# A change to a kernel

A Trainium2 kernel in raw Bass. Each change is traced through the code before it is run; then its result is given, and at the end why.

## The inputs

From the reference program:

~~~python
kernel_name = 'mk_gnn_preln_d2_gnn_r32_7ff68d'
~~~

The reference program's inputs, by name, type and shape:

~~~text
x: float32 [256, 512]
src: int32 [4352]
dst: int32 [4352]
L0_gnn_W: float32 [512, 512]
L0_gnn_b: float32 [512]
L0_gnn_diffusion_weights: float32 [4]
L1_gnn_W1: float32 [512, 2048]
L1_gnn_b1: float32 [2048]
L1_gnn_W2: float32 [2048, 512]
L1_gnn_b2: float32 [512]
~~~

## The kernel

This version passes the check below. Parts that the changes do not touch are left out, as marked.

~~~python
from contextlib import ExitStack
import concourse.bass as bass
from concourse import mybir
F32 = mybir.dt.float32
F32R = mybir.dt.float32r
BF16 = mybir.dt.bfloat16
I32 = mybir.dt.int32
ALU = mybir.AluOpType
ACT = mybir.ActivationFunctionType
AX = mybir.AxisListType
P = 128
EPS = 1e-5
NORM_FLOOR = 1e-12
GROUP = 64
TINY = 1e-30
def gnn_block(nc, x, src, dst, w, b, dw, w1, b1, w2, b2, out):
    N, D = x.shape
    E = src.shape[0]
    H = w1.shape[1]
    NT = N // P
    DT = D // P
    HT = H // P
    ET = E // P
    NG = D // GROUP
    UNIT = DT * D
    UPM = H // D
    PER = D // P
    PAIRS = ET // 2
    assert ET % 2 == 0 and NT == 2
    ONEHOTS = 4
    GROUPS = [2] * ((PAIRS - 3) // 2) + [1] * (PAIRS - (PAIRS - 3) // 2 * 2)
    HALF = D // 2
    ZR = 3
    WARM_START = 18
    WARM_NORM = 24, 8
    UNITS = 1 + 2 * UPM
    RAW = 3
    SLOTS = UNITS - 2
    slot = [u if u < SLOTS else u - SLOTS for u in range(UNITS)]
    with ExitStack() as ctx:
        def sb(name, shape, dt=F32):
            return ctx.enter_context(nc.sbuf_tensor(name, shape, dt))
        def sem(name):
            return ctx.enter_context(nc.semaphore(name))
# ... lines 45 to 48 left out
        work = sb("work", [P, NT, D])
        temp = sb("temp", [P, NT, D])
        feat_hi = sb("feat_hi", [P, DT, N], F32R)
        feat_lo = sb("feat_lo", [P, DT, N], F32R)
        node_hi = sb("node_hi", [P, NT, D], F32R)
        node_lo = sb("node_lo", [P, NT, D], F32R)
# ... lines 55 to 59 left out
        m_t = sb("m_t", [P, NT, N], F32R)
        s_adj = sb("s_adj", [P, NT, N], F32R)
        poly_hi = sb("poly_hi", [P, NT, N], F32R)
        poly_lo = sb("poly_lo", [P, NT, N], F32R)
        b_hi = sb("b_hi", [P, NT, N], F32R)
        b_lo = sb("b_lo", [P, NT, N], F32R)
        column = sb("column", [P, N, 2], BF16)
        row = sb("row", [P, NT])
        ones_r = sb("ones_r", [P, P], F32R)
        eye = sb("eye", [P, NT, N])
        ident_b = sb("ident_b", [P, P], BF16)
        filler = ones_r[:].bitcast(BF16)
        wi_hi = sb("wi_hi", [P, 3, P], F32R)
        wi_lo = sb("wi_lo", [P, 3, P], F32R)
        edge_i = sb("edge_i", [P, 2, ET], I32)
        edge_b = sb("edge_b", [P, PAIRS, 2, 2], BF16)
        ready = sb("ready", [P, 1])
        diag_r = sb("diag_r", [P, NT, N], F32R)
        bias0 = temp[0:1, 0, :]
        bias0_hi = b_hi[0:1].rearrange("p t n -> p (t n)")
        bias0_lo = b_lo[0:1].rearrange("p t n -> p (t n)")
        deg_root_hi = diag_r[0:1, 0, :]
        deg_root_lo = s_adj[0:1, 0, :]
        bias2 = sb("bias2", [1, D])
        bias2_hi = poly_hi[0:1].rearrange("p t n -> p (t n)")
        bias2_lo = poly_lo[0:1].rearrange("p t n -> p (t n)")
        bias1_rows = sb("bias1_rows", [HT, P])
        bias1 = sb("bias1", [P, HT])
        dw_sb = sb("dw_sb", [P, 4])
# ... lines 89 to 97 left out
            sb(n, [P, NT]) for n in ("var_eps2", "rstd2", "scale2", "shift2"))
        row_sum = sb("row_sum", [P, NT])
        r_inv = sb("r_inv", [P, NT])
        r_w3, r_w3_lo = (sb(n, [P, NT]) for n in ("r_w3", "r_w3_lo"))
        r_w3_hi = sb("r_w3_hi", [P, NT], F32R)
        deg = sb("deg", [P, NT])
        dinv = sb("dinv", [P, NT])
        dinv_eye = work[:, 1, 0:N].rearrange("p (t n) -> p t n", n=P)
# ... lines 106 to 111 left out
        ps = [ctx.enter_context(nc.psum_tensor(f"bank{i}", [P, 512], F32)) for i in range(8)]
        ps_count = [ps[0], ps[1]]
        ps_h0t = [ps[2], ps[3]]
        ps_bias1 = ps[6][:, 0:HT]
        ps_q = [ps[4], ps[5]]
        ps_tr = [ps[6], ps[7]]
        ps_kp = [ps[2], ps[3]]
        ps_b = [ps[6], ps[7]]
        ps_deg = [ps[2][:, 384:386], ps[3][:, 384:386]]
        ps_dinv = ps[2][:, 0:N]
        ps_bq = [ps[0], ps[1]]
        ps_agg = [ps[0], ps[1], ps[2], ps[3]]
        ps_z = [ps[6], ps[7], ps[0]]
        V_PARTS = [(0, slice(0, D), ps[2]), (1, slice(0, HALF), ps[3]), (1, slice(HALF, D), ps[1])]
        ps_out = [ps[4], ps[5]]
        halves = [slice(k * HALF, (k + 1) * HALF) for k in range(2)]
        ps_deg_root = ps[5][0:1, 0:N]
        ident = eye[:, 0, 0:P]
        w_eye = temp[:, 1, 0:3 * P].rearrange("p (k n) -> p k n", n=P)
        edges_in, dw_in, bias0_in, bias1_in, bias2_in = (
            sem(n) for n in ("edges_in", "dw_in", "bias0_in", "bias1_in", "bias2_in"))
        x_in = [sem(f"x_in{t}") for t in range(NT)]
        unit_in = [sem(f"unit_in{u}") for u in range(UNITS)]
        stored = sem("stored")
        w_eye_done = sem("w_eye_done")
        iota_done, consts_done, rstd_done, dinv_done, rstd2_done, bias0_lo_done, bias2_lo_done = (
            sem(n) for n in ("iota_done", "consts_done", "rstd_done", "dinv_done", "rstd2_done", "bias0_lo_done",
                             "bias2_lo_done"))
# ... lines 140 to 143 left out
        table_ready = sem("table_ready")
        count_done = [sem(f"count_done{t}") for t in range(NT)]
        poly_hi_done = [sem(f"poly_hi_done{t}") for t in range(NT)]
        h0_done, bias0_hi_done, bias1_done, h0t_hi_done, wi_hi_done = (
            sem(n) for n in ("h0_done", "bias0_hi_done", "bias1_done", "h0t_hi_done", "wi_hi_done"))
        b_hi_done, q_hi_done, relu_done, dinv_row_done, deg_root_hi_done, bias2_hi_done = (
            sem(n) for n in ("b_hi_done", "q_hi_done", "relu_done", "dinv_row_done", "deg_root_hi_done",
                             "bias2_hi_done"))
# ... lines 152 to 154 left out
        ones_done, ident_done, m_t_done, r_hi_done, h1_norm_done = (
            sem(n) for n in ("ones_done", "ident_done", "m_t_done", "r_hi_done", "h1_norm_done"))
        eye_done, var_done, shift_done, onehot_done, h0t_lo_done, s_done, r_done = (
            sem(n) for n in ("eye_done", "var_done", "shift_done", "onehot_done", "h0t_lo_done", "s_done", "r_done"))
        wi_lo_done, poly_lo_done, b_lo_done, q_lo_done, deg_done, dinv_eye_done = (
            sem(n) for n in ("wi_lo_done", "poly_lo_done", "b_lo_done", "q_lo_done", "deg_done", "dinv_eye_done"))
        x1_done, var2_done, shift2_done, h1_lo_done, agg_done, diag_r_done = (
            sem(n) for n in ("x1_done", "var2_done", "shift2_done", "h1_lo_done", "agg_done", "diag_r_done"))
        z_hi_done, z_lo_done, v_lo_done, sum_done, scaled_done, deg_root_lo_done, dve_own = (
            sem(n) for n in ("z_hi_done", "z_lo_done", "v_lo_done", "sum_done", "scaled_done",
                             "deg_root_lo_done", "dve_own"))
        half_done = [sem(f"half_done{k}") for k in range(2)]
        agg_lo_done = sem("agg_lo_done")
        counted, h0t_ps_done, bias1_ps_done, tr_ps_done, kp_ps_done, b_ps_done, q_ps_done = (
            sem(n) for n in ("counted", "h0t_ps_done", "bias1_ps_done", "tr_ps_done", "kp_ps_done", "b_ps_done",
                             "q_ps_done"))
        deg_ps_done, dinv_ps_done, deg_root_ps_done, bq_ps_done, agg_ps_done, z_ps_done, z_used, v_ps_done, out_ps_done = (
            sem(n) for n in ("deg_ps_done", "dinv_ps_done", "deg_root_ps_done", "bq_ps_done", "agg_ps_done", "z_ps_done", "z_used",
# ... lines 173 to 178 left out
        def unit_dram(u):
            return w_rows if u == 0 else w1_rows[u - 1] if u <= UPM else w2_rows[u - 1 - UPM]
        def w_part(part, c):
            return part[:, slot[0], c, :]
        def w1_part(part, c, j):
            return part[:, slot[1 + j // PER], c, (j % PER) * P:(j % PER + 1) * P]
        def w2_part(part, j):
            return part[:, slot[1 + UPM + j // PER], j % PER, :]
        def work_feat(c):
            return work[:].rearrange("p t d -> p (t d)")[:, c * N:(c + 1) * N]
        def split_waits(eng, u, part_done):
            if u == UNITS - 2:
                eng.wait_ge(q_ps_done, NT)
            if u == UNITS - 1:
                eng.wait_ge(z_ps_done, PER)
        block = ctx.enter_context(nc.Block())
        @block.sync
        def _(sp):
# ... lines 197 to 199 left out
            for u in range(UNITS):
# ... lines 201 to 204 left out
                if u == RAW - 1:
                    sp.dma_start(bias1_rows[:], b1.rearrange("(j p) -> j p", p=P)).then_inc(bias1_in, 16)
                    sp.dma_start(bias2[:], b2.rearrange("(o k) -> o k", o=1)).then_inc(bias2_in, 16)
            for t in range(NT):
                for k, at in enumerate(halves):
                    sp.wait_ge(half_done[k], t + 1)
                    sp.dma_start(out_rows[t][:, at], work[:, t, at]).then_inc(stored, 16)
            sp.wait_ge(stored, 16 * NT * len(halves))
        @block.gpsimd
        def _(pool):
            nc.gpsimd.iota(column[:], [[1, N], [0, 2]], base=0, channel_multiplier=0,
                           allow_small_or_imprecise_dtypes=True).then_inc(iota_done, 1)
            nc.gpsimd.iota(row[:], [[P, NT]], base=0, channel_multiplier=1,
                           allow_small_or_imprecise_dtypes=True).then_inc(iota_done, 1)
            nc.gpsimd.memset(minus_half[:], -0.5).then_inc(consts_done, 1)
            nc.gpsimd.memset(tiny[:], TINY).then_inc(consts_done, 1)
            pool.wait_ge(dw_in, 16)
            pool.wait_ge(eye_done, NT)
            for k in range(3):
                nc.gpsimd.tensor_scalar(w_eye[:, k, :], ident, dw_sb[:, k:k + 1], 0.0, ALU.mult,
                                        ALU.add).then_inc(w_eye_done, 1)
            pool.wait_ge(bias0_hi_done, 1)
            nc.gpsimd.tensor_tensor(bias0_lo, bias0, bias0_hi.bitcast(F32),
                                    ALU.subtract).then_inc(bias0_lo_done, 1)
            pool.wait_ge(consts_done, 1)
            pool.wait_ge(var_done, 1)
            nc.gpsimd.tensor_tensor(rstd[:], var_eps[:], minus_half[:], ALU.pow).then_inc(rstd_done, 1)
            def split_lo(u, c):
                pool.wait_ge(hi_done[u], c + 1)
                split_waits(pool, u, lo_done)
                nc.gpsimd.tensor_tensor(wt_lo[:, slot[u], c, :], raw[:, u % RAW, c, :],
                                        wt_hi[:, slot[u], c, :].bitcast(F32), ALU.subtract).then_inc(lo_done[u], 1)
            pool.wait_ge(w_eye_done, 3)
            pool.wait_ge(wi_hi_done, 1)
            nc.gpsimd.tensor_tensor(wi_lo[:], w_eye, wi_hi[:].bitcast(F32), ALU.subtract).then_inc(wi_lo_done, 1)
            for c in range(DT):
                split_lo(0, c)
            for c in range(DT):
                split_lo(1, c)
            for c in range(DT):
                split_lo(2, c)
            pool.wait_ge(bias2_hi_done, 1)
            nc.gpsimd.tensor_tensor(bias2_lo, bias2[:], bias2_hi.bitcast(F32), ALU.subtract).then_inc(bias2_lo_done, 1)
            pool.wait_ge(deg_done, NT)
            nc.gpsimd.tensor_tensor(dinv[:], deg[:], minus_half[:], ALU.pow).then_inc(dinv_done, 1)
            pool.wait_ge(dinv_done, 1)
            nc.gpsimd.tensor_tensor(deg_root[:], deg[:], dinv[:], ALU.mult).then_inc(deg_root_done, 1)
            nc.gpsimd.tensor_scalar(floor_scale[:], dinv[:], 1.0 / NORM_FLOOR, 0.0, ALU.mult,
                                    ALU.add).then_inc(floor_scale_done, 1)
            for c in range(2):
                split_lo(3, c)
            pool.wait_ge(var2_done, 1)
            nc.gpsimd.tensor_tensor(rstd2[:], var_eps2[:], minus_half[:], ALU.pow).then_inc(rstd2_done, 1)
            for c in range(2, DT):
                split_lo(3, c)
            for c in range(2):
                split_lo(4, c)
# ... lines 262 to 268 left out
            for t in range(NT):
                pool.wait_ge(scaled_done, t + 1)
                nc.gpsimd.tensor_tensor(work[:, t, halves[0]], temp[:, t, halves[0]], x_sb[:, t, halves[0]],
                                        ALU.add).then_inc(half_done[0], 1)
        @block.scalar
        def _(act):
            act.dma_start(edge_i[:, 1, :], dst.rearrange("(p t) -> p t", t=ET)).then_inc(edges_in, 16)
            act.dma_start(dw_sb[:], dw.partition_broadcast(P)).then_inc(dw_in, 16)
            act.dma_start(bias0, b.rearrange("(o k) -> o k", o=1)).then_inc(bias0_in, 16)
            def split_hi(u, c):
                if c == 0:
                    act.wait_ge(unit_in[u], 16)
                    split_waits(act, u, hi_done)
                nc.scalar.activation(wt_hi[:, slot[u], c, :], raw[:, u % RAW, c, :], ACT.Copy).then_inc(hi_done[u], 1)
            act.wait_ge(ones_done, 1)
            nc.scalar.activation(ready[:], ones_r[:, 0:1].bitcast(F32), ACT.Sqrt).then_inc(table_ready, 1)
            act.wait_ge(bias0_in, 16)
            nc.scalar.activation(bias0_hi, bias0, ACT.Copy).then_inc(bias0_hi_done, 1)
            act.wait_ge(w_eye_done, 3)
            nc.scalar.activation(wi_hi[:], w_eye, ACT.Copy).then_inc(wi_hi_done, 1)
            act.wait_ge(shift_done, 1)
            for t in range(NT):
                nc.scalar.activation(work[:, t, :], x_sb[:, t, :], ACT.Relu, bias=shift[:, t:t + 1],
                                     scale=rstd[:, t:t + 1]).then_inc(h0_done, 1)
            for c in range(2):
                split_hi(0, c)
            for t in range(2):
                act.wait_ge(h0t_ps_done, t + 1)
                nc.scalar.activation(feat_hi[:, 2 * t:2 * t + 2, :], ps_h0t[t][:].rearrange("p (c n) -> p c n", n=N),
                                     ACT.Copy).then_inc(h0t_hi_done, 1)
                split_hi(0, 2 + t)
            for c in range(DT):
                split_hi(1, c)
            for c in range(2):
                split_hi(2, c)
            act.wait_ge(counted, PAIRS)
            nc.scalar.activation(count_b[:, 0, :], ps_count[0][:, 0:N], ACT.Copy).then_inc(count_done[0], 1)
            def q_hi(t):
                act.wait_ge(q_ps_done, t + 1)
                nc.scalar.activation(node_hi[:, t, :], ps_q[t][:], ACT.Copy).then_inc(q_hi_done, 1)
            act.wait_ge(r_hi_done, 1)
            nc.scalar.activation(poly_hi[:, 0, :], s_adj[:, 0, :].bitcast(F32), ACT.Copy,
                                 scale=r_w3_hi[:, 0:1].bitcast(F32)).then_inc(poly_hi_done[0], 1)
            q_hi(0)
            split_hi(2, 2)
            for t in range(NT):
                act.wait_ge(kp_ps_done, t + 1)
                nc.scalar.activation(poly_hi[:, t, :], ps_kp[t][:, 0:N], ACT.Copy,
                                     scale=r_inv[:, t:t + 1]).then_inc(poly_hi_done[t], 1)
            split_hi(2, 3)
            for t in range(NT):
                act.wait_ge(b_ps_done, t + 1)
                nc.scalar.activation(b_hi[:, t, :], ps_b[t][:, 0:N], ACT.Copy).then_inc(b_hi_done, 1)
            act.wait_ge(bias2_in, 16)
            nc.scalar.activation(bias2_hi, bias2[:], ACT.Copy).then_inc(bias2_hi_done, 1)
            q_hi(1)
            for c in range(2):
                split_hi(3, c)
            for t in range(NT):
                act.wait_ge(bq_ps_done, t + 1)
                nc.scalar.activation(temp[:, t, :], ps_bq[t][:], ACT.Relu, scale=r_inv[:, t:t + 1]).then_inc(relu_done, 1)
            act.wait_ge(dinv_ps_done, 1)
            nc.scalar.activation(dinv_row[:], ps_dinv, ACT.Copy).then_inc(dinv_row_done, 1)
            split_hi(3, 2)
            act.wait_ge(deg_root_ps_done, 1)
            nc.scalar.activation(deg_root_hi, ps_deg_root, ACT.Copy).then_inc(deg_root_hi_done, 1)
            act.wait_ge(bias1_ps_done, 1)
            nc.scalar.activation(bias1[:], ps_bias1, ACT.Copy).then_inc(bias1_done, 1)
            split_hi(3, 3)
            act.wait_ge(shift2_done, 1)
            nc.scalar.activation(node_hi[:, 0, :], x_sb[:, 0, :], ACT.Relu, bias=shift2[:, 0:1],
                                 scale=scale2[:, 0:1]).then_inc(h1_hi_done, 1)
            for t in range(1, NT):
                act.wait_ge(h1_norm_done, t)
                nc.scalar.activation(node_hi[:, t, :], temp[:, t, :], ACT.Relu).then_inc(h1_hi_done, 1)
            for c in range(2):
                split_hi(4, c)
# ... lines 346 to 379 left out
        def _(dve):
            own = [0]
            def mine(ins):
                own[0] += 1
                ins.then_inc(dve_own, 1)
                return own[0]
            def after(ins):
                dve.wait_ge(dve_own, mine(ins))
# ... lines 388 to 396 left out
            def onehot(g):
                q, n = sum(GROUPS[:g]), GROUPS[g]
                if q + n > ONEHOTS:
                    dve.wait_ge(counted, q + n - ONEHOTS)
                full = [P, 2 * n, N, 2]
                nc.vector.tensor_tensor(
                    onehots[:, q % ONEHOTS:q % ONEHOTS + n].rearrange("p q s v e -> p (q s) v e"),
                    edge_b[:, q:q + n].rearrange("p q s e -> p (q s) e").unsqueeze(2).broadcast_to(full),
                    column[:].unsqueeze(1).broadcast_to(full), ALU.is_equal).then_inc(onehot_done, n)
# ... lines 406 to 412 left out
            dve.wait_ge(dve_own, n_aggr)
            nc.vector.tensor_scalar(var_eps[:], mean_var[:, :, 1], EPS, None, ALU.add).then_inc(var_done, 1)
            onehot(1)
            dve.wait_ge(rstd_done, 1)
            nc.vector.scalar_tensor_tensor(out=shift[:], in0=mean_var[:, :, 0], scalar=-1.0, in1=rstd[:],
                                           op0=ALU.mult, op1=ALU.mult).then_inc(shift_done, 1)
            for g in range(2, len(GROUPS)):
                onehot(g)
            for k in range(2):
                dve.wait_ge(h0t_hi_done, k + 1)
                nc.vector.tensor_tensor(feat_lo[:, 2 * k:2 * k + 2, :], ps_h0t[k][:].rearrange("p (c n) -> p c n", n=N),
                                        feat_hi[:, 2 * k:2 * k + 2, :].bitcast(F32), ALU.subtract).then_inc(h0t_lo_done, 1)
            dve.wait_ge(counted, PAIRS)
            nc.vector.tensor_copy(count_b[:, 1, :], ps_count[1][:, 0:N]).then_inc(count_done[1], 1)
            for t in range(NT):
                dve.wait_ge(tr_ps_done, t + 1)
                nc.vector.scalar_tensor_tensor(out=s_adj[:, t, :], in0=ps_tr[t][:, 0:N], scalar=1.0,
                                               in1=eye[:, t, :], op0=ALU.min, op1=ALU.add,
                                               accum_out=row_sum[:, t:t + 1]).then_inc(s_done, 1)
            dve.wait_ge(s_done, NT)
            after(nc.vector.reciprocal(r_inv[:], row_sum[:]))
            nc.vector.tensor_scalar(r_w3_hi[:], r_inv[:], dw_sb[:, 3:4], None, ALU.mult).then_inc(r_hi_done, 1)
            n_w3 = mine(nc.vector.tensor_scalar(r_w3[:], r_inv[:], dw_sb[:, 3:4], None, ALU.mult))
            dve.wait_ge(r_hi_done, 1)
            nc.vector.tensor_scalar(poly_hi[:, 1, :], s_adj[:, 1, :].bitcast(F32), r_w3_hi[:, 1:2].bitcast(F32), None,
                                    ALU.mult).then_inc(poly_hi_done[1], 1)
            dve.wait_ge(dve_own, n_w3)
            after(nc.vector.tensor_tensor(r_w3_lo[:], r_w3[:], r_w3_hi[:].bitcast(F32), ALU.subtract))
            for t in range(NT):
                nc.vector.tensor_scalar(poly_lo[:, t, :], s_adj[:, t, :].bitcast(F32), r_w3_lo[:, t:t + 1], None,
                                        ALU.mult).then_inc(poly_lo_done, 1)
            for t in range(NT):
                nc.vector.tensor_scalar(diag_r[:, t, :], eye[:, t, :], row_sum[:, t:t + 1], None, ALU.mult).then_inc(diag_r_done, 1)
            def q_lo(t):
                dve.wait_ge(q_hi_done, t + 1)
                nc.vector.tensor_tensor(node_lo[:, t, :], ps_q[t][:], node_hi[:, t, :].bitcast(F32),
                                        ALU.subtract).then_inc(q_lo_done, 1)
            q_lo(0)
            for t in range(NT):
                dve.wait_ge(count_done[t], 1)
                nc.vector.tensor_tensor(m_t[:, t, :], ps_count[t][:, 0:N], eye[:, t, :], ALU.add).then_inc(m_t_done, 1)
            for t in range(NT):
                dve.wait_ge(poly_hi_done[t], 2)
                nc.vector.scalar_tensor_tensor(out=poly_lo[:, t, :], in0=ps_kp[t][:, 0:N], scalar=r_inv[:, t:t + 1],
                                               in1=poly_hi[:, t, :].bitcast(F32), op0=ALU.mult,
                                               op1=ALU.subtract).then_inc(poly_lo_done, 1)
            for t in range(NT):
                dve.wait_ge(b_hi_done, t + 1)
                nc.vector.tensor_tensor(b_lo[:, t, :], ps_b[t][:, 0:N], b_hi[:, t, :].bitcast(F32),
                                        ALU.subtract).then_inc(b_lo_done, 1)
            q_lo(1)
            for t in range(NT):
                dve.wait_ge(deg_ps_done, t + 1)
                nc.vector.tensor_copy(deg[:, t:t + 1], ps_deg[t][:, 0:1]).then_inc(deg_done, 1)
            for t in range(NT):
                dve.wait_ge(dinv_done, 1)
                nc.vector.tensor_scalar(dinv_eye[:, t, :], ident, dinv[:, t:t + 1], None, ALU.mult).then_inc(dinv_eye_done, 1)
            def x1(t):
                dve.wait_ge(relu_done, t + 1)
                nc.vector.tensor_tensor(x_sb[:, t, :], temp[:, t, :], x_sb[:, t, :], ALU.add).then_inc(x1_done, 1)
            def x1_stats(t):
                dve.wait_ge(x1_done, t + 1)
                return mine(nc.vector.bn_stats(stats2[:, t, :], x_sb[:, t, :]))
            def x1_norm(t):
                return nc.vector.tensor_scalar(temp[:, t, :], x_sb[:, t, :], mean_var2[:, t, 0:1],
                                               scale2[:, t:t + 1], ALU.subtract, ALU.mult)
            def h1_lo(t):
                dve.wait_ge(h1_hi_done, t + 1)
                for k in range(2):
                    at = slice(k * HALF, (k + 1) * HALF)
                    nc.vector.scalar_tensor_tensor(out=node_lo[:, t, at], in0=temp[:, t, at], scalar=0.0,
                                                   in1=node_hi[:, t, at].bitcast(F32), op0=ALU.max,
                                                   op1=ALU.subtract).then_inc(h1_lo_done, 1)
# ... lines 486 to 558 left out
        def _(pe):
            def product(bank, terms, done=None, start=True, stop=True, skip_group_check=False):
                for i, (stationary, moving) in enumerate(terms):
                    last = nc.tensor.matmul(bank, stationary, moving, start=start and i == 0,
                                            stop=stop and i == len(terms) - 1, skip_group_check=skip_group_check)
                if done is not None:
                    last.then_inc(done, 1)
            def q_terms(t):
                at = slice(t * P, (t + 1) * P)
                return ([(ones_r[0:1, :], bias0_hi), (ones_r[0:1, :], bias0_lo)]
                        + [(feat_hi[:, c, at], w_part(wt_hi, c)) for c in range(DT)]
                        + [(feat_hi[:, c, at], w_part(wt_lo, c)) for c in range(DT)]
                        + [(feat_lo[:, c, at], w_part(wt_hi, c)) for c in range(DT)])
            terms = [q_terms(t) for t in range(NT)]
            LAST = len(terms[0])
            def q_part(t, first, end):
                product(ps_q[t][:], terms[t][first:end], q_ps_done if end == LAST else None, start=first == 0,
                        stop=end == LAST)
            def keep_warm(bank, count):
                for _ in range(count):
                    nc.tensor.matmul(bank[:, 0:N], filler[:, 0:P], filler, start=True, stop=True)
            pe.wait_ge(ones_done, 1)
            keep_warm(ps_q[0], WARM_START)
            for q in range(PAIRS):
# ... lines 583 to 593 left out
                if q in (5, 7):
                    k = (q - 5) // 2
                    pe.wait_ge(h0_done, NT)
                    for c in (2 * k, 2 * k + 1):
                        for n in range(NT):
                            at = (c % 2) * N + n * P
                            last = nc.tensor.transpose(ps_h0t[k][:, at:at + P], work[:, n, c * P:(c + 1) * P], ident)
                    last.then_inc(h0t_ps_done, 1)
                if q in (11, 13):
                    k = (q - 11) // 2
                    pe.wait_ge(h0t_hi_done, k + 1)
                    pe.wait_ge(hi_done[0], 2 * k + 2)
                    q_part(0, 2 + 2 * k, 4 + 2 * k)
            q_part(1, 2, 4)
            for t in range(NT):
# ... lines 609 to 611 left out
                for s in range(NT):
                    pe.wait_ge(count_done[s], 1)
                    last = nc.tensor.matmul(ps_tr[t][:, s * P:(s + 1) * P], count_b[:, s, t * P:(t + 1) * P], ident_b[:],
                                            start=False, stop=s == NT - 1, skip_group_check=True)
                last.then_inc(tr_ps_done, 1)
            pe.wait_ge(lo_done[0], DT)
            q_part(0, 6, 10)
            pe.wait_ge(h0t_lo_done, 2)
            q_part(0, 10, LAST)
            def times_wi(banks, k, start):
                for m in range(NT):
                    for part in (wi_hi, wi_lo):
                        nc.tensor.matmul(banks[m][:, 0:N], part[:, k, :], s_adj[:, m, :], start=start and part is wi_hi,
                                         stop=False, skip_group_check=True)
            def times_poly(banks, before, done):
                for c in range(NT):
                    pe.wait_ge(poly_hi_done[c], before + 1)
                    pe.wait_ge(poly_lo_done, before * NT + c + 1)
                    for m in range(NT):
                        at = slice(m * P, (m + 1) * P)
                        for part in (poly_hi, poly_lo):
                            last = nc.tensor.matmul(banks[m][:, 0:N], s_adj[:, c, at], part[:, c, :], start=False,
                                                    stop=c == NT - 1 and part is poly_lo, skip_group_check=True)
                        if c == NT - 1:
                            last.then_inc(done, 1)
            pe.wait_ge(s_done, NT)
            pe.wait_ge(wi_lo_done, 1)
            times_wi(ps_kp, 2, True)
            times_wi(ps_b, 1, True)
            q_part(1, 4, 7)
            times_poly(ps_kp, 0, kp_ps_done)
            pe.wait_ge(diag_r_done, NT)
            for m in range(NT):
                for part in (wi_hi, wi_lo):
                    nc.tensor.matmul(ps_b[m][:, 0:N], part[:, 0, :], diag_r[:, m, :], start=False,
                                     stop=False, skip_group_check=True)
            q_part(1, 7, 10)
            times_poly(ps_b, 1, b_ps_done)
            q_part(1, 10, LAST)
            pe.wait_ge(m_t_done, NT)
            for t in range(NT):
                product(ps_deg[t], [(m_t[:, s, t * P:(t + 1) * P], ones_r[:, 0:2]) for s in range(NT)], deg_ps_done)
            for s in range(NT):
                pe.wait_ge(b_lo_done, s + 1)
                pe.wait_ge(q_lo_done, s + 1)
                for t in range(NT):
                    at = slice(t * P, (t + 1) * P)
                    product(ps_bq[t][:], [(l[:, s, at], r[:, s, :]) for l, r in
                                          ((b_hi, node_hi), (b_lo, node_hi), (b_hi, node_lo))],
                            bq_ps_done if s == NT - 1 else None, start=s == 0, stop=s == NT - 1)
            pe.wait_ge(dinv_eye_done, NT)
            for t in range(NT):
                last = nc.tensor.matmul(ps_dinv[:, t * P:(t + 1) * P], ones_r[:].bitcast(F32), dinv_eye[:, t, :],
                                        start=True, stop=True)
            last.then_inc(dinv_ps_done, 1)
            pe.wait_ge(deg_root_done, 1)
            for t in range(NT):
                last = nc.tensor.matmul(ps_deg_root[:, t * P:(t + 1) * P], deg_root[:, t:t + 1], ident, start=True,
                                        stop=True)
            last.then_inc(deg_root_ps_done, 1)
            pe.wait_ge(bias1_in, 16)
            nc.tensor.transpose(ps_bias1, bias1_rows[:], ident[0:HT, 0:HT]).then_inc(bias1_ps_done, 1)
            keep_warm(ps_z[1], WARM_NORM[0])
            pe.wait_ge(deg_root_lo_done, 1)
            pe.wait_ge(bias2_lo_done, 1)
            for k, cols in enumerate(halves):
                for t in range(NT):
# ... lines 679 to 691 left out
            def hidden_high(j, c):
                product(ps_z[j % ZR][:, 0:N], [(w1_part(part, c, j), feat_hi[:, c, :]) for part in (wt_hi, wt_lo)],
                        start=c == 0, stop=False)
            def hidden_low(j, c):
                product(ps_z[j % ZR][:, 0:N], [(w1_part(wt_hi, c, j), feat_lo[:, c, :])],
                        z_ps_done if c == DT - 1 else None, start=False, stop=c == DT - 1)
            def hidden(j):
                pe.wait_ge(lo_done[1 + j // PER], DT)
                pe.wait_ge(z_done, j - ZR + 1)
                for c in range(DT):
                    hidden_high(j, c)
                for c in range(DT):
                    hidden_low(j, c)
            def project(j, part, done=None):
                t, cols, bank = part
                pe.wait_ge(z_lo_done, j + 1)
                pe.wait_ge(lo_done[1 + UPM + j // PER], j % PER + 1)
                at = slice(t * P, (t + 1) * P)
                product(bank[:, 0:cols.stop - cols.start], [(l[:, j % ZR, at], w2_part(r, j)[:, cols])
                                     for l, r in ((z_hi, wt_hi), (z_lo, wt_hi), (z_hi, wt_lo))],
                        done, start=j == 0, stop=j == HT - 1)
# ... lines 713 to 722 left out
            LAG = 2
# ... lines 724 to 740 left out
_INS = ['x', 'src', 'dst', 'L0_gnn_W', 'L0_gnn_b', 'L0_gnn_diffusion_weights', 'L1_gnn_W1', 'L1_gnn_b1', 'L1_gnn_W2',
        'L1_gnn_b2']
def kernel(**inputs):
# ... lines 744 to 749 left out
    for name in _INS:
        a = _np.ascontiguousarray(inputs[name])
        arrays[f"in_{name}"] = a
        args.append(nc.dram_tensor(f"in_{name}", a.shape, _mybir.dt.from_np(a.dtype), kind="ExternalInput").ap())
    out = nc.dram_tensor("out", inputs['x'].shape, _mybir.dt.float32, kind="ExternalOutput").ap()
# ... lines 755 to 758 left out
~~~

## The check

Each version is built for the chip and then run in the instruction-level simulator with its race detector on. The run must end, and the outputs must be finite and agree with the reference within bounds. A version can fail by a data race, a semaphore race, a deadlock, NaN or inf, wrong values, a read of memory that it has not written, or a refusal by the build. The simulator fills memory that was never written with NaN and refuses most reads of bytes that still belong to an earlier tile.

## Change 1, to the kernel above

~~~diff
--- before.py
+++ after.py
@@ -61,6 +61,7 @@
         s_adj = sb("s_adj", [P, NT, N], F32R)
         poly_hi = sb("poly_hi", [P, NT, N], F32R)
         poly_lo = sb("poly_lo", [P, NT, N], F32R)
+        b_sum = sb("b_sum", [P, NT, N])
         b_hi = sb("b_hi", [P, NT, N], F32R)
         b_lo = sb("b_lo", [P, NT, N], F32R)
         column = sb("column", [P, N, 2], BF16)
@@ -69,16 +70,13 @@
         eye = sb("eye", [P, NT, N])
         ident_b = sb("ident_b", [P, P], BF16)
         filler = ones_r[:].bitcast(BF16)
-        wi_hi = sb("wi_hi", [P, 3, P], F32R)
-        wi_lo = sb("wi_lo", [P, 3, P], F32R)
         edge_i = sb("edge_i", [P, 2, ET], I32)
         edge_b = sb("edge_b", [P, PAIRS, 2, 2], BF16)
         ready = sb("ready", [P, 1])
-        diag_r = sb("diag_r", [P, NT, N], F32R)
         bias0 = temp[0:1, 0, :]
         bias0_hi = b_hi[0:1].rearrange("p t n -> p (t n)")
         bias0_lo = b_lo[0:1].rearrange("p t n -> p (t n)")
-        deg_root_hi = diag_r[0:1, 0, :]
+        deg_root_hi = s_adj[0:1, 1, :]
         deg_root_lo = s_adj[0:1, 0, :]
         bias2 = sb("bias2", [1, D])
         bias2_hi = poly_hi[0:1].rearrange("p t n -> p (t n)")
@@ -98,8 +96,10 @@
             sb(n, [P, NT]) for n in ("var_eps2", "rstd2", "scale2", "shift2"))
         row_sum = sb("row_sum", [P, NT])
         r_inv = sb("r_inv", [P, NT])
-        r_w3, r_w3_lo = (sb(n, [P, NT]) for n in ("r_w3", "r_w3_lo"))
-        r_w3_hi = sb("r_w3_hi", [P, NT], F32R)
+        r_hi = sb("r_hi", [P, NT], F32R)
+        r_lo = sb("r_lo", [P, NT])
+        r_w3 = sb("r_w3", [P, NT])
+        r_w0 = sb("r_w0", [P, NT])
         deg = sb("deg", [P, NT])
         dinv = sb("dinv", [P, NT])
         dinv_eye = work[:, 1, 0:N].rearrange("p (t n) -> p t n", n=P)
@@ -115,7 +115,7 @@
         ps_bias1 = ps[6][:, 0:HT]
         ps_q = [ps[4], ps[5]]
         ps_tr = [ps[6], ps[7]]
-        ps_kp = [ps[2], ps[3]]
+        ps_srs = [ps[2], ps[3]]
         ps_b = [ps[6], ps[7]]
         ps_deg = [ps[2][:, 384:386], ps[3][:, 384:386]]
         ps_dinv = ps[2][:, 0:N]
@@ -127,13 +127,12 @@
         halves = [slice(k * HALF, (k + 1) * HALF) for k in range(2)]
         ps_deg_root = ps[5][0:1, 0:N]
         ident = eye[:, 0, 0:P]
-        w_eye = temp[:, 1, 0:3 * P].rearrange("p (k n) -> p k n", n=P)
         edges_in, dw_in, bias0_in, bias1_in, bias2_in = (
             sem(n) for n in ("edges_in", "dw_in", "bias0_in", "bias1_in", "bias2_in"))
         x_in = [sem(f"x_in{t}") for t in range(NT)]
         unit_in = [sem(f"unit_in{u}") for u in range(UNITS)]
         stored = sem("stored")
-        w_eye_done = sem("w_eye_done")
+        r_w0_done, b_base_done = sem("r_w0_done"), sem("b_base_done")
         iota_done, consts_done, rstd_done, dinv_done, rstd2_done, bias0_lo_done, bias2_lo_done = (
             sem(n) for n in ("iota_done", "consts_done", "rstd_done", "dinv_done", "rstd2_done", "bias0_lo_done",
                              "bias2_lo_done"))
@@ -144,8 +143,8 @@
         table_ready = sem("table_ready")
         count_done = [sem(f"count_done{t}") for t in range(NT)]
         poly_hi_done = [sem(f"poly_hi_done{t}") for t in range(NT)]
-        h0_done, bias0_hi_done, bias1_done, h0t_hi_done, wi_hi_done = (
-            sem(n) for n in ("h0_done", "bias0_hi_done", "bias1_done", "h0t_hi_done", "wi_hi_done"))
+        h0_done, bias0_hi_done, bias1_done, h0t_hi_done = (
+            sem(n) for n in ("h0_done", "bias0_hi_done", "bias1_done", "h0t_hi_done"))
         b_hi_done, q_hi_done, relu_done, dinv_row_done, deg_root_hi_done, bias2_hi_done = (
             sem(n) for n in ("b_hi_done", "q_hi_done", "relu_done", "dinv_row_done", "deg_root_hi_done",
                              "bias2_hi_done"))
@@ -156,17 +155,17 @@
             sem(n) for n in ("ones_done", "ident_done", "m_t_done", "r_hi_done", "h1_norm_done"))
         eye_done, var_done, shift_done, onehot_done, h0t_lo_done, s_done, r_done = (
             sem(n) for n in ("eye_done", "var_done", "shift_done", "onehot_done", "h0t_lo_done", "s_done", "r_done"))
-        wi_lo_done, poly_lo_done, b_lo_done, q_lo_done, deg_done, dinv_eye_done = (
-            sem(n) for n in ("wi_lo_done", "poly_lo_done", "b_lo_done", "q_lo_done", "deg_done", "dinv_eye_done"))
-        x1_done, var2_done, shift2_done, h1_lo_done, agg_done, diag_r_done = (
-            sem(n) for n in ("x1_done", "var2_done", "shift2_done", "h1_lo_done", "agg_done", "diag_r_done"))
+        b_sum_done, poly_lo_done, b_lo_done, q_lo_done, deg_done, dinv_eye_done = (
+            sem(n) for n in ("b_sum_done", "poly_lo_done", "b_lo_done", "q_lo_done", "deg_done", "dinv_eye_done"))
+        x1_done, var2_done, shift2_done, h1_lo_done, agg_done = (
+            sem(n) for n in ("x1_done", "var2_done", "shift2_done", "h1_lo_done", "agg_done"))
         z_hi_done, z_lo_done, v_lo_done, sum_done, scaled_done, deg_root_lo_done, dve_own = (
             sem(n) for n in ("z_hi_done", "z_lo_done", "v_lo_done", "sum_done", "scaled_done",
                              "deg_root_lo_done", "dve_own"))
         half_done = [sem(f"half_done{k}") for k in range(2)]
         agg_lo_done = sem("agg_lo_done")
-        counted, h0t_ps_done, bias1_ps_done, tr_ps_done, kp_ps_done, b_ps_done, q_ps_done = (
-            sem(n) for n in ("counted", "h0t_ps_done", "bias1_ps_done", "tr_ps_done", "kp_ps_done", "b_ps_done",
+        counted, h0t_ps_done, bias1_ps_done, tr_ps_done, srs_ps_done, b_ps_done, q_ps_done = (
+            sem(n) for n in ("counted", "h0t_ps_done", "bias1_ps_done", "tr_ps_done", "srs_ps_done", "b_ps_done",
                              "q_ps_done"))
         deg_ps_done, dinv_ps_done, deg_root_ps_done, bq_ps_done, agg_ps_done, z_ps_done, z_used, v_ps_done, out_ps_done = (
             sem(n) for n in ("deg_ps_done", "dinv_ps_done", "deg_root_ps_done", "bq_ps_done", "agg_ps_done", "z_ps_done", "z_used",
@@ -218,11 +217,6 @@
                            allow_small_or_imprecise_dtypes=True).then_inc(iota_done, 1)
             nc.gpsimd.memset(minus_half[:], -0.5).then_inc(consts_done, 1)
             nc.gpsimd.memset(tiny[:], TINY).then_inc(consts_done, 1)
-            pool.wait_ge(dw_in, 16)
-            pool.wait_ge(eye_done, NT)
-            for k in range(3):
-                nc.gpsimd.tensor_scalar(w_eye[:, k, :], ident, dw_sb[:, k:k + 1], 0.0, ALU.mult,
-                                        ALU.add).then_inc(w_eye_done, 1)
             pool.wait_ge(bias0_hi_done, 1)
             nc.gpsimd.tensor_tensor(bias0_lo, bias0, bias0_hi.bitcast(F32),
                                     ALU.subtract).then_inc(bias0_lo_done, 1)
@@ -234,13 +228,21 @@
                 split_waits(pool, u, lo_done)
                 nc.gpsimd.tensor_tensor(wt_lo[:, slot[u], c, :], raw[:, u % RAW, c, :],
                                         wt_hi[:, slot[u], c, :].bitcast(F32), ALU.subtract).then_inc(lo_done[u], 1)
-            pool.wait_ge(w_eye_done, 3)
-            pool.wait_ge(wi_hi_done, 1)
-            nc.gpsimd.tensor_tensor(wi_lo[:], w_eye, wi_hi[:].bitcast(F32), ALU.subtract).then_inc(wi_lo_done, 1)
             for c in range(DT):
                 split_lo(0, c)
             for c in range(DT):
                 split_lo(1, c)
+            pool.wait_ge(dw_in, 16)
+            pool.wait_ge(s_done, NT)
+            nc.gpsimd.tensor_scalar(r_w0[:], row_sum[:], dw_sb[:, 0:1], 0.0, ALU.mult, ALU.add).then_inc(r_w0_done, 1)
+            pool.wait_ge(r_w0_done, 1)
+            for t in range(NT):
+                nc.gpsimd.tensor_scalar(b_sum[:, t, :], eye[:, t, :], r_w0[:, t:t + 1], 0.0, ALU.mult,
+                                        ALU.add).then_inc(b_base_done, 1)
+            for t in range(NT):
+                pool.wait_ge(b_base_done, t + 1)
+                nc.gpsimd.scalar_tensor_tensor(out=b_sum[:, t, :], in0=s_adj[:, t, :].bitcast(F32), scalar=dw_sb[:, 1:2],
+                                               in1=b_sum[:, t, :], op0=ALU.mult, op1=ALU.add).then_inc(b_base_done, 1)
             for c in range(DT):
                 split_lo(2, c)
             pool.wait_ge(bias2_hi_done, 1)
@@ -284,8 +286,6 @@
             nc.scalar.activation(ready[:], ones_r[:, 0:1].bitcast(F32), ACT.Sqrt).then_inc(table_ready, 1)
             act.wait_ge(bias0_in, 16)
             nc.scalar.activation(bias0_hi, bias0, ACT.Copy).then_inc(bias0_hi_done, 1)
-            act.wait_ge(w_eye_done, 3)
-            nc.scalar.activation(wi_hi[:], w_eye, ACT.Copy).then_inc(wi_hi_done, 1)
             act.wait_ge(shift_done, 1)
             for t in range(NT):
                 nc.scalar.activation(work[:, t, :], x_sb[:, t, :], ACT.Relu, bias=shift[:, t:t + 1],
@@ -308,17 +308,18 @@
                 nc.scalar.activation(node_hi[:, t, :], ps_q[t][:], ACT.Copy).then_inc(q_hi_done, 1)
             act.wait_ge(r_hi_done, 1)
             nc.scalar.activation(poly_hi[:, 0, :], s_adj[:, 0, :].bitcast(F32), ACT.Copy,
-                                 scale=r_w3_hi[:, 0:1].bitcast(F32)).then_inc(poly_hi_done[0], 1)
+                                 scale=r_hi[:, 0:1].bitcast(F32)).then_inc(poly_hi_done[0], 1)
             q_hi(0)
             split_hi(2, 2)
-            for t in range(NT):
-                act.wait_ge(kp_ps_done, t + 1)
-                nc.scalar.activation(poly_hi[:, t, :], ps_kp[t][:, 0:N], ACT.Copy,
-                                     scale=r_inv[:, t:t + 1]).then_inc(poly_hi_done[t], 1)
+            act.wait_ge(r_done, 1)
+            for t in range(NT):
+                act.wait_ge(srs_ps_done, t + 1)
+                nc.scalar.activation(poly_hi[:, t, :], ps_srs[t][:, 0:N], ACT.Copy,
+                                     scale=r_w3[:, t:t + 1]).then_inc(poly_hi_done[t], 1)
             split_hi(2, 3)
             for t in range(NT):
-                act.wait_ge(b_ps_done, t + 1)
-                nc.scalar.activation(b_hi[:, t, :], ps_b[t][:, 0:N], ACT.Copy).then_inc(b_hi_done, 1)
+                act.wait_ge(b_sum_done, t + 1)
+                nc.scalar.activation(b_hi[:, t, :], b_sum[:, t, :], ACT.Copy).then_inc(b_hi_done, 1)
             act.wait_ge(bias2_in, 16)
             nc.scalar.activation(bias2_hi, bias2[:], ACT.Copy).then_inc(bias2_hi_done, 1)
             q_hi(1)
@@ -431,18 +432,17 @@
                                                accum_out=row_sum[:, t:t + 1]).then_inc(s_done, 1)
             dve.wait_ge(s_done, NT)
             after(nc.vector.reciprocal(r_inv[:], row_sum[:]))
-            nc.vector.tensor_scalar(r_w3_hi[:], r_inv[:], dw_sb[:, 3:4], None, ALU.mult).then_inc(r_hi_done, 1)
-            n_w3 = mine(nc.vector.tensor_scalar(r_w3[:], r_inv[:], dw_sb[:, 3:4], None, ALU.mult))
+            nc.vector.tensor_copy(r_hi[:], r_inv[:]).then_inc(r_hi_done, 1)
+            dve.wait_ge(dw_in, 16)
+            nc.vector.tensor_scalar(r_w3[:], r_inv[:], dw_sb[:, 3:4], None, ALU.mult).then_inc(r_done, 1)
             dve.wait_ge(r_hi_done, 1)
-            nc.vector.tensor_scalar(poly_hi[:, 1, :], s_adj[:, 1, :].bitcast(F32), r_w3_hi[:, 1:2].bitcast(F32), None,
+            n_lo = mine(nc.vector.tensor_tensor(r_lo[:], r_inv[:], r_hi[:].bitcast(F32), ALU.subtract))
+            nc.vector.tensor_scalar(poly_hi[:, 1, :], s_adj[:, 1, :].bitcast(F32), r_hi[:, 1:2].bitcast(F32), None,
                                     ALU.mult).then_inc(poly_hi_done[1], 1)
-            dve.wait_ge(dve_own, n_w3)
-            after(nc.vector.tensor_tensor(r_w3_lo[:], r_w3[:], r_w3_hi[:].bitcast(F32), ALU.subtract))
-            for t in range(NT):
-                nc.vector.tensor_scalar(poly_lo[:, t, :], s_adj[:, t, :].bitcast(F32), r_w3_lo[:, t:t + 1], None,
+            dve.wait_ge(dve_own, n_lo)
+            for t in range(NT):
+                nc.vector.tensor_scalar(poly_lo[:, t, :], s_adj[:, t, :].bitcast(F32), r_lo[:, t:t + 1], None,
                                         ALU.mult).then_inc(poly_lo_done, 1)
-            for t in range(NT):
-                nc.vector.tensor_scalar(diag_r[:, t, :], eye[:, t, :], row_sum[:, t:t + 1], None, ALU.mult).then_inc(diag_r_done, 1)
             def q_lo(t):
                 dve.wait_ge(q_hi_done, t + 1)
                 nc.vector.tensor_tensor(node_lo[:, t, :], ps_q[t][:], node_hi[:, t, :].bitcast(F32),
@@ -453,12 +453,20 @@
                 nc.vector.tensor_tensor(m_t[:, t, :], ps_count[t][:, 0:N], eye[:, t, :], ALU.add).then_inc(m_t_done, 1)
             for t in range(NT):
                 dve.wait_ge(poly_hi_done[t], 2)
-                nc.vector.scalar_tensor_tensor(out=poly_lo[:, t, :], in0=ps_kp[t][:, 0:N], scalar=r_inv[:, t:t + 1],
+                nc.vector.scalar_tensor_tensor(out=poly_lo[:, t, :], in0=ps_srs[t][:, 0:N], scalar=r_w3[:, t:t + 1],
                                                in1=poly_hi[:, t, :].bitcast(F32), op0=ALU.mult,
                                                op1=ALU.subtract).then_inc(poly_lo_done, 1)
             for t in range(NT):
+                dve.wait_ge(b_base_done, NT + t + 1)
+                n_b = mine(nc.vector.scalar_tensor_tensor(out=b_sum[:, t, :], in0=ps_srs[t][:, 0:N], scalar=dw_sb[:, 2:3],
+                                                          in1=b_sum[:, t, :], op0=ALU.mult, op1=ALU.add))
+            for t in range(NT):
+                dve.wait_ge(dve_own, n_b - NT + 1 + t)
+                dve.wait_ge(b_ps_done, t + 1)
+                nc.vector.tensor_tensor(b_sum[:, t, :], ps_b[t][:, 0:N], b_sum[:, t, :], ALU.add).then_inc(b_sum_done, 1)
+            for t in range(NT):
                 dve.wait_ge(b_hi_done, t + 1)
-                nc.vector.tensor_tensor(b_lo[:, t, :], ps_b[t][:, 0:N], b_hi[:, t, :].bitcast(F32),
+                nc.vector.tensor_tensor(b_lo[:, t, :], b_sum[:, t, :], b_hi[:, t, :].bitcast(F32),
                                         ALU.subtract).then_inc(b_lo_done, 1)
             q_lo(1)
             for t in range(NT):
@@ -618,11 +626,6 @@
             q_part(0, 6, 10)
             pe.wait_ge(h0t_lo_done, 2)
             q_part(0, 10, LAST)
-            def times_wi(banks, k, start):
-                for m in range(NT):
-                    for part in (wi_hi, wi_lo):
-                        nc.tensor.matmul(banks[m][:, 0:N], part[:, k, :], s_adj[:, m, :], start=start and part is wi_hi,
-                                         stop=False, skip_group_check=True)
             def times_poly(banks, before, done):
                 for c in range(NT):
                     pe.wait_ge(poly_hi_done[c], before + 1)
@@ -630,35 +633,32 @@
                     for m in range(NT):
                         at = slice(m * P, (m + 1) * P)
                         for part in (poly_hi, poly_lo):
-                            last = nc.tensor.matmul(banks[m][:, 0:N], s_adj[:, c, at], part[:, c, :], start=False,
-                                                    stop=c == NT - 1 and part is poly_lo, skip_group_check=True)
+                            last = nc.tensor.matmul(banks[m][:, 0:N], s_adj[:, c, at], part[:, c, :],
+                                                    start=c == 0 and part is poly_hi,
+                                                    stop=c == NT - 1 and part is poly_lo)
                         if c == NT - 1:
                             last.then_inc(done, 1)
+            q_part(1, 4, 5)
             pe.wait_ge(s_done, NT)
-            pe.wait_ge(wi_lo_done, 1)
-            times_wi(ps_kp, 2, True)
-            times_wi(ps_b, 1, True)
-            q_part(1, 4, 7)
-            times_poly(ps_kp, 0, kp_ps_done)
-            pe.wait_ge(diag_r_done, NT)
-            for m in range(NT):
-                for part in (wi_hi, wi_lo):
-                    nc.tensor.matmul(ps_b[m][:, 0:N], part[:, 0, :], diag_r[:, m, :], start=False,
-                                     stop=False, skip_group_check=True)
-            q_part(1, 7, 10)
+            times_poly(ps_srs, 0, srs_ps_done)
+            q_part(1, 5, 10)
             times_poly(ps_b, 1, b_ps_done)
             q_part(1, 10, LAST)
             pe.wait_ge(m_t_done, NT)
             for t in range(NT):
                 product(ps_deg[t], [(m_t[:, s, t * P:(t + 1) * P], ones_r[:, 0:2]) for s in range(NT)], deg_ps_done)
-            for s in range(NT):
-                pe.wait_ge(b_lo_done, s + 1)
-                pe.wait_ge(q_lo_done, s + 1)
-                for t in range(NT):
-                    at = slice(t * P, (t + 1) * P)
-                    product(ps_bq[t][:], [(l[:, s, at], r[:, s, :]) for l, r in
-                                          ((b_hi, node_hi), (b_lo, node_hi), (b_hi, node_lo))],
-                            bq_ps_done if s == NT - 1 else None, start=s == 0, stop=s == NT - 1)
+            for l, r, l_done, r_done in ((b_hi, node_hi, b_hi_done, q_hi_done), (b_lo, node_hi, b_lo_done, q_hi_done)):
+                for s in range(NT):
+                    pe.wait_ge(l_done, s + 1)
+                    pe.wait_ge(r_done, s + 1)
+                    for t in range(NT):
+                        product(ps_bq[t][:], [(l[:, s, t * P:(t + 1) * P], r[:, s, :])], start=l is b_hi and s == 0,
+                                stop=False)
+            for t in range(NT):
+                for s in range(NT):
+                    pe.wait_ge(q_lo_done, s + 1)
+                    product(ps_bq[t][:], [(b_hi[:, s, t * P:(t + 1) * P], node_lo[:, s, :])],
+                            bq_ps_done if s == NT - 1 else None, start=False, stop=s == NT - 1)
             pe.wait_ge(dinv_eye_done, NT)
             for t in range(NT):
                 last = nc.tensor.matmul(ps_dinv[:, t * P:(t + 1) * P], ones_r[:].bitcast(F32), dinv_eye[:, t, :],
~~~

### Trace

1. Hunks in order.
- SBUF: `b_sum` [P,NT,N] fp32 is added; `wi_hi`, `wi_lo`, `diag_r` go; `deg_root_hi` moves to `s_adj[0:1, 1, :]`; `r_hi`, `r_lo`, `r_w0` are added.
- Names: `ps_kp` becomes `ps_srs` (banks 2, 3); `w_eye` and its semaphores go; `r_w0_done`, `b_base_done`, `b_sum_done`, `srs_ps_done` appear.
- Pool: the `w_eye` and `wi_lo` work goes; `r_w0` and the `b_sum` base come after `split_lo(1, c)`.
- ACT: scales become `r_hi` and `r_w3`; `b_hi` is copied from `b_sum`.
- DVE: `r_hi`, `r_w3`, `r_lo`; two new passes over `b_sum`.
- PE: `times_wi` and the diagonal products go; `times_poly` starts its own group; the `ps_bq` loop is split.

2. Is the arithmetic the same? Before: K = w2·S + S·(r·w3·S), then B = w1·S + S·(r·K) + w0·diag(row_sum). Now `ps_srs` = S·r·S, the second operand is `r_w3`·`ps_srs`, and B = S·r·w3·S·r·S + w2·S·r·S + w1·S + w0·diag(row_sum). Expanding the first gives the same four terms. The hi/lo split stays on `poly` and `b`; `r_hi + r_lo` restores `r_inv`, and `s_adj` holds only 0, 1 and 2 by `ALU.min` with 1 plus `eye`. Values agree up to rounding.

3. Removed waits: did Pool's early `dw_in` wait protect others? Pool waits `dw_in` again before `r_w0`; DVE waits `dw_in, 16` before `r_w3`, which also covers its later read of `dw_sb[:, 2:3]`. Closed.

4. Pool counts. `r_w0` follows `s_done >= 2`, so both `row_sum` columns are written. `b_base_done` goes 1, 2 for the diagonal and 3, 4 for the sums. The second loop waits 1 for t=0 and 2 for t=1. Could 2 be met by diagonal 0 plus sum 0? The sum comes after diagonal 1 in Pool's queue, and the operands are elementwise: each Q7 core handles its own 16 partitions in FIFO order. DVE waits 3 and 4, which name sums 0 and 1. All operands are SBUF, so the PSUM ban on this engine is not touched. The Trainium skill does not say whether this engine takes `scalar_tensor_tensor`; nothing printed refuses it.

5. DVE's own chain. `after(reciprocal)` completes before `r_hi`; `r_hi_done` precedes the `r_lo` subtraction and `poly_hi[:, 1, :]`; `dve_own >= n_lo` precedes the `r_lo` reads. The skill's Vector page says a same-engine read after write needs such a wait. For `b_sum`, with n_b the second instruction's number, the waits are n_b−1 for t=0 and n_b for t=1. `b_lo` reads `b_sum` after `b_hi_done`, itself after `b_sum_done`. `r_w3` in the second `poly_lo` pass is behind `poly_hi_done[t] >= 2`, which ACT raises only after `r_done`. The chains hold.

6. First pass on PE. Banks 2 and 3: `h0t_lo_done >= 2` precedes `times_poly(ps_srs, 0, ...)`, so old readers have ended. For c=0 each bank gets `start` on its `poly_hi` term only; for c=1 bank 2 raises `srs_ps_done` to 1, bank 3 to 2. ACT overwrites `poly_hi[:, 0, :]` at 1, when both c=0 uses are complete, and `[:, 1, :]` at 2. Banks 6 and 7 were released by `s_done >= 2`. `poly_lo_done` runs 1, 2 then 3, 4 against waits 1, 2, 3, 4. No early overwrite.

7. Aliases. `b_hi` row 0 is `bias0_hi`, read by PE's bias terms. Those go before `times_poly(ps_b, ...)` on PE if issued in the left-out lines; ACT's write follows `b_sum_done`, behind `b_ps_done`. `bias2_hi` overwrites row 0 of `poly_hi` after both `b_sum_done` waits, hence after both `b_ps_done` values. `deg_root_hi` overwrites `s_adj[0:1, 1, :]` after `deg_root_ps_done`, behind Pool's sums, DVE's passes and PE's products. These close.

8. The `ps_bq` loop: does reusing the name `r_done` as a loop variable matter? It is local to the PE function, and the DVE and ACT functions still see the semaphore. `start` is true once per bank, at `b_hi`, s=0; `stop` falls at s=1 of the `node_lo` terms. Bank 0 ends before bank 1, with `bq_ps_done` 1 then 2. `m_t_done >= 2` was waited earlier, so the `ps_count` readers of banks 0 and 1 are through.

9. Deadlock? DVE's new wait on `b_base_done` needs Pool past `split_lo(1, 3)`, which needs `hi_done[1] = 4`, issued by ACT before `counted`. ACT's `b_hi` needs `b_sum_done`, behind `b_ps_done`; PE reaches that from `poly_lo_done = 4`, signalled by DVE before its first `b_sum` pass. PE waits for `b_hi_done` only afterwards. There is no cycle.

10. Banks 2 and 3 again. DVE's first `b_sum` pass reads `ps_srs[t][:, 0:N]` after the second `poly_lo`. PE writes `ps_deg`, columns 384:386 of the same banks, after `poly_lo_done = 4`, the last c=1 products, `q_part(1, 10, LAST)` and `m_t_done`. Does a semaphore order that write after the new DVE read? None does: `b_sum_done` is not waited on by PE there. The bytes are disjoint (0:256 against 384:386), and `start` clears written bits, not data, so values are safe. A collision needs both at one time.

11. Timing of that pair. DVE needs two PSUM reads of 256 columns: about (120+256)/0.96, or 390 ns each, 0.8 µs in all. PE from the same signal has four products of 256 columns and four of 512, 3072 columns or about 1.3 µs warm at one column a cycle, before the first `ps_deg`. If Pool's base is ready, the reads end first. Pool's four `b_sum` operations start at `s_done`, while DVE and PE still have the whole first product and ACT's second copies before them. Overlap is possible if Pool lags, but not the expected schedule.

12. Space falls: 2 KiB for `b_sum` against 5 KiB removed.

13. Forecast: arithmetic, counts and aliases close. The riskiest new access is DVE's read of `ps_srs` beside PE's `ps_deg` write in the same bank; `ps_deg = [ps[2][:, 384:386], ps[3][:, 384:386]]` keeps the bytes apart and PE's preceding products keep the times apart. A bank-wide ordering check would make it a data race, which is the main remaining risk. A pass is expected, with moderate confidence.

Verdict before the run: it passes the check (chance of passing: 62 in 100).

### Result

The version was refused by the build.

~~~text
ValueError: I-121: Engine Pool is invalid for TensorScalarPtr instruction. Must be DVE. A scalar_tensor_tensor runs only on the Vector engine (DVE), and the compiler refuses the program. Use nc.vector.scalar_tensor_tensor
  line 755, in kernel: gnn_block(nc, *args, out)
  line 212, in gnn_block: @block.gpsimd
  line 244, in _: nc.gpsimd.scalar_tensor_tensor(out=b_sum[:, t, :], in0=s_adj[:, t, :].bitcast(F32), scalar=dw_sb[:, 1:2],
~~~

## Trying a fix

The build refuses I-121, a TensorScalarPtr on Pool: line 244 issues `nc.gpsimd.scalar_tensor_tensor`, which runs only on DVE. Lines 755 and 212 are the call and the Pool block. The change put this operation into the second `b_base_done` loop; trace step 4 assumed that nothing refused it. As one fused instruction, the sum `w1 * s_adj + b_sum` must therefore run on DVE, after Pool's diagonal for the same t. DVE already owns `s_adj` and has waited for `dw_in`. Pool then raises `b_base_done` only to 2, so the waits for 3 and 4 must become 1 and 2, and a `dve_own` wait must separate the new writes from the `ps_srs` pass. The move delays that pass, whose order against PE's `ps_deg` writes in banks 2 and 3 step 11 left to timing; PE needs a wait on `b_sum_done`.

~~~diff
--- before.py
+++ after.py
@@ -240,8 +240,4 @@
                 nc.gpsimd.tensor_scalar(b_sum[:, t, :], eye[:, t, :], r_w0[:, t:t + 1], 0.0, ALU.mult,
                                         ALU.add).then_inc(b_base_done, 1)
-            for t in range(NT):
-                pool.wait_ge(b_base_done, t + 1)
-                nc.gpsimd.scalar_tensor_tensor(out=b_sum[:, t, :], in0=s_adj[:, t, :].bitcast(F32), scalar=dw_sb[:, 1:2],
-                                               in1=b_sum[:, t, :], op0=ALU.mult, op1=ALU.add).then_inc(b_base_done, 1)
             for c in range(DT):
                 split_lo(2, c)
@@ -458,5 +454,10 @@
                                                op1=ALU.subtract).then_inc(poly_lo_done, 1)
             for t in range(NT):
-                dve.wait_ge(b_base_done, NT + t + 1)
+                dve.wait_ge(b_base_done, t + 1)
+                n_base = mine(nc.vector.scalar_tensor_tensor(out=b_sum[:, t, :], in0=s_adj[:, t, :].bitcast(F32),
+                                                             scalar=dw_sb[:, 1:2], in1=b_sum[:, t, :],
+                                                             op0=ALU.mult, op1=ALU.add))
+            for t in range(NT):
+                dve.wait_ge(dve_own, n_base - NT + 1 + t)
                 n_b = mine(nc.vector.scalar_tensor_tensor(out=b_sum[:, t, :], in0=ps_srs[t][:, 0:N], scalar=dw_sb[:, 2:3],
                                                           in1=b_sum[:, t, :], op0=ALU.mult, op1=ALU.add))
@@ -646,4 +647,5 @@
             q_part(1, 10, LAST)
             pe.wait_ge(m_t_done, NT)
+            pe.wait_ge(b_sum_done, NT)
             for t in range(NT):
                 product(ps_deg[t], [(m_t[:, s, t * P:(t + 1) * P], ones_r[:, 0:2]) for s in range(NT)], deg_ps_done)
~~~

The operation moves to the engine that accepts it, with the same operands and sum. `b_base_done` reaches 2 and is waited for at 1 and 2; the `dve_own` numbers order both in-place passes. PE's new wait adds no cycle, because `b_sum_done` needs only `b_ps_done`, issued earlier on PE, and it orders all `ps_srs` reads before `ps_deg`. No space is added. The remaining risk is a later fault that the build refusal hid, likely in a left-out line. Chance of passing: 83 in 100.

The patched version passed the check.

The run confirms that `scalar_tensor_tensor` on DVE is accepted and that the counts hold; the patched version was not run on a chip. The patch cures the fault. "needs only `b_ps_done`" is false: `b_sum_done` also needs Pool's `b_base_done` and the `dve_own` waits, though no cycle follows. PE's added wait gives up overlap of `ps_deg` with DVE's sums, and no run tested whether the check needs it. Pool gives up the w1 term.

## Why change 1 failed

The rule that decides the case comes from the build's message: on this chip's engines the fused scalar and tensor form belongs to DVE alone. Operands, memories and semaphore counts play no part in such a refusal. Before the change the w1 term was formed on PE by `times_wi(ps_b, 1, True)`, so Pool never needed the fused form; its printed arithmetic was `tensor_tensor` and `tensor_scalar`.

On a chip. The build refuses this version, so no program exists and nothing reaches a chip.

The trace in hindsight. Step 4 went wrong. It stopped at the right instruction and closed with "nothing printed refuses it", so absence of a rule was taken as permission. In the printed first kernel every `scalar_tensor_tensor` is on `nc.vector`, while printed Pool arithmetic is only `tensor_tensor` and `tensor_scalar`. That made the added line the first of its kind on that engine, a warning though not a proof, and it should have lowered the chance given.

Step 13 then named the `ps_srs` read beside the `ps_deg` write as the riskiest access. Steps 10 and 11 left that pair to timing estimates, and timing orders nothing. Step 10's "so values are safe" and step 13's "keep the times apart" claimed too much: by the Trainium skill's PSUM page, a TensorE write and a VectorE read that meet in one bank and quadrant collide even at disjoint columns, and the read can return wrong data. The patched version puts PE's wait for `b_sum_done` before the `ps_deg` products, which orders the pair; whether the check would object without that wait was not run.

To carry over. When a change issues an instruction on an engine where the printed kernel never issues it, check that engine's support for that exact instruction first; `scalar_tensor_tensor` is refused on Pool, so legal operands there do not show that the engine takes the instruction.
